# Regrouping of the peeled and looped trips over adjacency chunks and query pairs, with one arrival semaphore for the resident tiles and a later split of the last stationary group

A Trainium2 kernel in raw Bass, reviewed for correctness before it was run.

## The reference

~~~python
import numpy as np
import jax
import jax.numpy as jnp
def _softmax(x, axis=-1):
    return jax.nn.softmax(x, axis=axis)
def _gelu(x):
    return jax.nn.gelu(x, approximate=True)
def _silu(x):
    return jax.nn.silu(x)
def _sigmoid(x):
    return jax.nn.sigmoid(x)
def _layernorm(x, axis=-1, eps=1e-05):
    m = jnp.mean(x, axis=axis, keepdims=True)
    v = jnp.var(x, axis=axis, keepdims=True)
    return (x - m) / jnp.sqrt(v + eps)
def _scatter_add(tgt, idx, src, axis=0):
    return tgt.at[idx].add(src)
def _segment_sum(src, seg, n):
    return jax.ops.segment_sum(src, seg, n)
kernel_name = 'mk_adj_resnorm_d4_adj_r2_9172c1'
def setup_inputs(seed: int=0):
    np.random.seed(seed)
    _w = jnp.asarray
    def _rec_inputs():
        import jax
        import jax.numpy as jnp
        _gk = jax.random.key(seed)
        x = -0.000929 + 1 * jax.random.normal(jax.random.fold_in(_gk, 1), (4096, 128), jnp.float32)
        _w = (1.0 + jnp.arange(4096, dtype=jnp.float32)) ** (-0.5)
        _w = _w / _w.mean()
        _pij = jnp.clip(0.00390625 * _w[:, None] * _w[None, :], 0.0, 1.0)
        _a = jax.random.uniform(jax.random.fold_in(_gk, 2), (4096, 4096)) < _pij
        _a = jnp.logical_or(_a, jnp.eye(4096, dtype=bool))
        _af = _a.astype(jnp.float32)
        _af = _af * jax.random.uniform(jax.random.fold_in(_gk, 3), (4096, 4096), jnp.float32, 0.05, 1)
        adj = _af
        return (x, adj)
    x, adj = _rec_inputs()
    def _L0_gnn_setup():
        import jax, jax.numpy as jnp
        import numpy as np
        N = 4096
        F_IN = 128
        F_OUT = 128
        key = jax.random.key(seed)
        k1, k2, k3, k4, k5 = jax.random.split(key, 5)
        x = jax.random.normal(k1, (N, F_IN), dtype=jnp.float32)
        adj = jax.random.uniform(k2, (N, N), dtype=jnp.float32)
        kernel = jax.random.normal(k3, (F_IN, F_OUT), dtype=jnp.float32) * 0.05
        bias = jax.random.normal(k4, (F_OUT,), dtype=jnp.float32) * 0.05
        beta = jax.random.uniform(k5, (N,), dtype=jnp.float32)
        return {'x': x, 'adj': adj, 'kernel': kernel, 'bias': bias, 'beta': beta}
    _L0_gnn_all = _L0_gnn_setup()
    _L0_gnn_in = {k: v for k, v in _L0_gnn_all.items() if k in ('kernel', 'bias', 'beta')}
    del _L0_gnn_all
    def _L1_gnn_setup():
        import jax, jax.numpy as jnp
        import numpy as np
        N, D_IN, F1, F2, D_OUT = (5000, 128, 20, 20, 128)
        def _gcn(h, adj, W, b):
            return adj @ (h @ W) + b
        key = jax.random.key(seed)
        ks = jax.random.split(key, 8)
        x = jax.random.normal(ks[0], (N, D_IN), dtype=jnp.float32)
        adj = jax.random.uniform(ks[1], (N, N), dtype=jnp.float32)
        def glorot(k, fi, fo):
            s = 1.0 / np.sqrt(fi)
            return jax.random.uniform(k, (fi, fo), dtype=jnp.float32, minval=-s, maxval=s)
        W1 = glorot(ks[2], D_IN, F1)
        b1 = jnp.zeros((F1,), jnp.float32)
        W2 = glorot(ks[3], F1, F2)
        b2 = jnp.zeros((F2,), jnp.float32)
        W3 = glorot(ks[4], F2, D_OUT)
        b3 = jnp.zeros((D_OUT,), jnp.float32)
        return {'x': x, 'adj': adj, 'W1': W1, 'b1': b1, 'W2': W2, 'b2': b2, 'W3': W3, 'b3': b3}
    _L1_gnn_all = _L1_gnn_setup()
    _L1_gnn_in = {k: v for k, v in _L1_gnn_all.items() if k in ('W1', 'b1', 'W2', 'b2', 'W3', 'b3')}
    del _L1_gnn_all
    def _L2_gnn_setup():
        import jax, jax.numpy as jnp
        import numpy as np
        OVERFLOW_MARGIN = 1e-08
        N, D, OUT = (4096, 128, 128)
        key = jax.random.key(seed)
        k1, k2, k3 = jax.random.split(key, 3)
        values = jax.random.normal(k1, (N, D), dtype=jnp.float32)
        adjacency = jax.random.uniform(k2, (N, N), dtype=jnp.float32)
        W = jax.random.normal(k3, (D, OUT), dtype=jnp.float32) * 0.05
        b = jnp.zeros((OUT,), dtype=jnp.float32)
        return {'values': values, 'adjacency': adjacency, 'W': W, 'b': b}
    _L2_gnn_all = _L2_gnn_setup()
    _L2_gnn_in = {k: v for k, v in _L2_gnn_all.items() if k in ('W', 'b')}
    del _L2_gnn_all
    def _L3_gnn_setup():
        import jax, jax.numpy as jnp
        import numpy as np
        N = 4096
        D = 128
        def _xavier(key, shape):
            fan_in, fan_out = shape
            limit = float(np.sqrt(6.0 / (fan_in + fan_out)))
            return jax.random.uniform(key, shape, jnp.float32, -limit, limit)
        key = jax.random.key(seed)
        kH, kA, k1, k2, k3, k4 = jax.random.split(key, 6)
        return {'H': jax.random.normal(kH, (N, D), jnp.float32), 'adj': jax.random.uniform(kA, (N, N), jnp.float32), 'W_l': _xavier(k1, (D, D)), 'W_r': _xavier(k2, (D, D)), 'W_h': _xavier(k3, (D, D)), 'W_g': _xavier(k4, (D, D)), 'gamma': jnp.zeros((1,), jnp.float32)}
    _L3_gnn_all = _L3_gnn_setup()
    _L3_gnn_in = {k: v for k, v in _L3_gnn_all.items() if k in ('W_l', 'W_r', 'W_h', 'W_g', 'gamma')}
    del _L3_gnn_all
    return {'x': x, 'adj': adj, 'L0_gnn_kernel': _L0_gnn_in['kernel'], 'L0_gnn_bias': _L0_gnn_in['bias'], 'L0_gnn_beta': _L0_gnn_in['beta'], 'L1_gnn_W1': _L1_gnn_in['W1'], 'L1_gnn_b1': _L1_gnn_in['b1'], 'L1_gnn_W2': _L1_gnn_in['W2'], 'L1_gnn_b2': _L1_gnn_in['b2'], 'L1_gnn_W3': _L1_gnn_in['W3'], 'L1_gnn_b3': _L1_gnn_in['b3'], 'L2_gnn_W': _L2_gnn_in['W'], 'L2_gnn_b': _L2_gnn_in['b'], 'L3_gnn_W_l': _L3_gnn_in['W_l'], 'L3_gnn_W_r': _L3_gnn_in['W_r'], 'L3_gnn_W_h': _L3_gnn_in['W_h'], 'L3_gnn_W_g': _L3_gnn_in['W_g'], 'L3_gnn_gamma': _L3_gnn_in['gamma']}
def reference(x, adj, L0_gnn_kernel, L0_gnn_bias, L0_gnn_beta, L1_gnn_W1, L1_gnn_b1, L1_gnn_W2, L1_gnn_b2, L1_gnn_W3, L1_gnn_b3, L2_gnn_W, L2_gnn_b, L3_gnn_W_l, L3_gnn_W_r, L3_gnn_W_h, L3_gnn_W_g, L3_gnn_gamma):
    import jax
    import jax.numpy as jnp
    def _L0_gnn_ref(x, adj, kernel, bias, beta):
        import jax, jax.numpy as jnp
        import numpy as np
        N = 4096
        F_IN = 128
        F_OUT = 128
        inv_deg = 1.0 / (jnp.sum(adj, axis=1) + beta)
        agg = adj @ x + beta[:, None] * x
        out = inv_deg[:, None] * agg @ kernel + bias
        return out
    def _L1_gnn_ref(x, adj, W1, b1, W2, b2, W3, b3):
        import jax, jax.numpy as jnp
        import numpy as np
        N, D_IN, F1, F2, D_OUT = (5000, 128, 20, 20, 128)
        def _gcn(h, adj, W, b):
            return adj @ (h @ W) + b
        h = jax.nn.relu(_gcn(x, adj, W1, b1))
        h = jax.nn.relu(_gcn(h, adj, W2, b2))
        h = jax.nn.relu(_gcn(h, adj, W3, b3))
        return jax.nn.relu(h + x)
    def _L2_gnn_ref(values, adjacency, W, b):
        import jax, jax.numpy as jnp
        import numpy as np
        OVERFLOW_MARGIN = 1e-08
        N, D, OUT = (4096, 128, 128)
        fc_sc = values @ W + b
        d = jnp.sum(adjacency, axis=1)
        d_inv_sqrt = 1.0 / (jnp.sqrt(d) + OVERFLOW_MARGIN)
        laplacian = adjacency * d_inv_sqrt[:, None] * d_inv_sqrt[None, :]
        return laplacian @ fc_sc
    def _L3_gnn_ref(H, adj, W_l, W_r, W_h, W_g, gamma):
        import jax, jax.numpy as jnp
        import numpy as np
        N = 4096
        D = 128
        def _xavier(key, shape):
            fan_in, fan_out = shape
            limit = float(np.sqrt(6.0 / (fan_in + fan_out)))
            return jax.random.uniform(key, shape, jnp.float32, -limit, limit)
        H_l = H @ W_l
        H_r = H @ W_r
        S = H_l @ H_r.T
        beta = jax.nn.softmax(S, axis=-1)
        B = beta @ H
        O = B @ W_h @ W_g
        return adj @ H + gamma * O
    x = _layernorm(x + _L0_gnn_ref(x, adj, L0_gnn_kernel, L0_gnn_bias, L0_gnn_beta), axis=-1)
    x = _layernorm(x + _L1_gnn_ref(x, adj, L1_gnn_W1, L1_gnn_b1, L1_gnn_W2, L1_gnn_b2, L1_gnn_W3, L1_gnn_b3), axis=-1)
    x = _layernorm(x + _L2_gnn_ref(x, adj, L2_gnn_W, L2_gnn_b), axis=-1)
    x = _layernorm(x + _L3_gnn_ref(x, adj, L3_gnn_W_l, L3_gnn_W_r, L3_gnn_W_h, L3_gnn_W_g, L3_gnn_gamma), axis=-1)
    return x
_drawn_inputs = setup_inputs
def setup_inputs(seed=0):
    import zlib
    import numpy as np
    out = dict(_drawn_inputs(seed))
    spreads = {'L1_gnn_b1': (0.0, 0.1),
     'L1_gnn_b2': (0.0, 0.8),
     'L1_gnn_b3': (0.0, 0.8),
     'L2_gnn_b': (0.0, 0.1)}
    factors = {'L0_gnn_beta': 8.0}
    for name, (base, spread) in spreads.items():
        noise = np.random.default_rng([zlib.crc32(name.encode()), seed]).standard_normal(out[name].shape)
        drawn = base * np.exp(spread * noise) if base else spread * noise
        out[name] = jnp.asarray(drawn.astype(out[name].dtype))
    for name, factor in factors.items():
        out[name] = (out[name] * factor).astype(out[name].dtype)
    return out
~~~

## The kernel before

This version passed the check below.

Parts that the change does not touch are left out, as marked.

~~~python
from contextlib import ExitStack
import numpy as np
import concourse.bass as bass
from concourse import mybir
F32 = mybir.dt.float32
F32R = mybir.dt.float32r
ALU = mybir.AluOpType
ACT = mybir.ActivationFunctionType
AX_X = mybir.AxisListType.X
P = 128
N = 4096
D = 128
H = 20
NB = N // P
CB = 4
CW = CB * P
NC = NB // CB
GB = 4
NG = NB // GB
NS = NG - 1
TW = GB * CW
NSWEEP = 6
NARROW = (1, 2, 3)
RAW = 4
EPS = 1e-5
SQRT_GUARD = 1e-8
QB = 2
QW = QB * P
NQ = NB // QB
NSTEP = NB // 2
EQ = 4
EW = N // EQ
STAGES = {
# ... lines 34 to 41 left out
def build(nc, adj_t, x_in, beta_in, ident_in, comb_in, w, out):
    with ExitStack() as ctx:
        def sb(name, shape, dt=F32, on=ctx):
            return on.enter_context(nc.sbuf_tensor(name, shape, dt))
        def bank(name):
            return ctx.enter_context(nc.psum_tensor(name, [P, CW], F32))
# ... lines 48 to 72 left out
        with ExitStack() as swp:
            resident = sb("resident", [P, NC * TW], F32, swp)
            raw = sb("raw", [P, RAW, TW], F32, swp)
            t_hi = sb("t_hi", [P, 2, TW], F32R, swp)
            t_lo = sb("t_lo", [P, 2, TW], F32R, swp)
            at = sb("at", [P, CW], F32, swp)
            xt = sb("xt", [P, CW], F32, swp)
# ... lines 80 to 94 left out
            mx = [sb(f"mx{i}", [P, QB * NC], F32, att) for i in range(2)]
            mxr = sb("mxr", [P, QB], F32, att)
            nm = [sb(f"nm{i}", [P, QB], F32, att) for i in range(2)]
            ls = [sb(f"ls{i}", [P, QB * EQ], F32, att) for i in range(2)]
            lsum, lrec, lg = (sb(n, [P, QB], F32, att) for n in ("lsum", "lrec", "lg"))
            stats_a = sb("stats_a", [P, QB, 6], F32, att)
            mv_a = sb("mv_a", [P, QB, 2], F32, att)
            ve_a, std_a, rstd_a, nmr_a = (sb(n, [P, NB], F32, att) for n in ("ve_a", "std_a", "rstd_a", "nmr_a"))
        acc = [bank("acc0"), bank("acc1")]
        rs = [bank("rs0"), bank("rs1")]
        e0, e1, e2, e3 = (bank(f"e{i}") for i in range(4))
        def sem(name):
            return ctx.enter_context(nc.semaphore(name))
        past_wait = sem("past_wait")
        const_in, memset_done, out_done = sem("const_in"), sem("memset_done"), sem("out_done")
        x_in0, x_in1 = sem("x_in0"), sem("x_in1")
        raw_in = [sem(f"raw_in{i}") for i in range(RAW)]
        res_in = [sem(f"res_in{i}") for i in range(2)]
        hi_done, lo_done, pe_tile, pe_acc = sem("hi_done"), sem("lo_done"), sem("pe_tile"), sem("pe_acc")
        st_hi_done, st_lo_done = sem("st_hi_done"), sem("st_lo_done")
        S = {k: sem(f"s_{k}") for k in STAGES}
        (k_mm, k_hi_done, k_lo_done, q_mm, q_hi_done, q_lo_done, s_mm, s_copied, max_done, negmax,
         exped, t_mm, ph_done, pl_done, pv_mm, bt_done, oh_mm, ct_done, og_mm, lsum_done, lrec_done,
         lg_done, o1_done, o2_done, sa_done, ga_done, mva_done, fin_ve, fin_std, fin_rc, fin_nmr,
         fin_x) = (sem(n) for n in (
            "k_mm k_hi_done k_lo_done q_mm q_hi_done q_lo_done s_mm s_copied max_done negmax "
            "exped t_mm ph_done pl_done pv_mm bt_done oh_mm ct_done og_mm lsum_done lrec_done "
            "lg_done o1_done o2_done sa_done ga_done mva_done fin_ve fin_std fin_rc fin_nmr fin_x").split())
        def cols(t, c, width=CW):
            return t[:, c * width:(c + 1) * width] if isinstance(c, int) else t[:, bass.ds(c * width, width)]
        def blocks(ap, n=CB):
            return ap.rearrange("p (b f) -> p b f", b=n)
        def spread(ap, n=CB, width=D):
            return ap.unsqueeze(2).broadcast_to([P, n, width])
        def over_blocks(ap, n=CB):
            return ap.unsqueeze(1).broadcast_to([P, n, D])
        def chunks(eng, step):
            for s in range(NSWEEP):
                step(s, 0, 0, 0)
                with eng.Fori(0, (NC - 2) // 2) as i:
                    step(s, i * 2 + 1, 1, i)
                    step(s, i * 2 + 2, 0, i + 1)
                step(s, NC - 1, 1, NC // 2 - 1)
        def first(c):
            return isinstance(c, int) and c == 0
        def before(s, c):
            return (s - 1, NC - 1) if first(c) else (s, c - 1)
        def tile_no(s, c, g):
            return c * NS + (s * NC * NS + g)
        def landed(s, c, g):
            per = (NS - 1 - g % RAW) // RAW + 1
            return c * (16 * per) + 16 * (per * NC * s + g // RAW + 1)
        def slot_last(s, c, g):
            return tile_no(s, c, g - RAW) if g >= RAW else tile_no(s, c - 1, g + (NS - 1 - g) // RAW * RAW)
        def group(t, g):
            return t[:, g * GB * D:(g + 1) * GB * D]
        def block_of(t, b):
            return t[:, b * D:(b + 1) * D]
        def pairs(eng, pair):
            pair(0, 0, True, False)
            with eng.Fori(0, (NQ - 4) // 2) as i:
                pair(i * 2 + 1, 1, False, False)
                pair(i * 2 + 2, 0, False, False)
            pair(NQ - 3, 1, False, False)
            pair(NQ - 2, 0, False, False)
            pair(NQ - 1, 1, False, True)
        SUB = [[0, 1], [2, 3]] + [[k + 2] for k in range(2, NSTEP - 2)] + [[], []]
        half = NB * D // 2
        consts = [(ident, ident_in), (comb, comb_in), (k0, w["L0_gnn_kernel"]), (w1, w["L1_gnn_W1"]),
                  (w2, w["L1_gnn_W2"]), (w3[0:H, :], w["L1_gnn_W3"]), (w3[H:2 * H, :], w["L1_gnn_W3"]),
                  (w_l2, w["L2_gnn_W"]), (w_q, w["L3_gnn_W_l"]), (w_k, w["L3_gnn_W_r"]),
                  (w_h, w["L3_gnn_W_h"]), (w_g, w["L3_gnn_W_g"]),
                  (b1, w["L1_gnn_b1"].rearrange("(h a) -> h a", a=1)),
                  (b2, w["L1_gnn_b2"].rearrange("(h a) -> h a", a=1)),
                  (bias0, w["L0_gnn_bias"].partition_broadcast(P)),
                  (bias3, w["L1_gnn_b3"].partition_broadcast(P)),
                  (bias_l2, w["L2_gnn_b"].partition_broadcast(P)),
                  (gamma, w["L3_gnn_gamma"].partition_broadcast(P)), (beta, beta_in)]
        n_const = 16 * len(consts)
        def alone(eng):
            eng.sem_inc(past_wait, 1)
        def source(s):
            return x if s in (0, 5) else v
        def wait_source(eng, s, g):
            if s == 0:
                eng.wait_ge(x_in0 if g < NG // 2 else x_in1, 16)
            elif s in (1, 2, 3):
                eng.wait_ge(S["uw"], done("uw", s - 1, g))
            elif s == 4:
                eng.wait_ge(S["vw"], done("vw", 3, g))
            else:
                eng.wait_ge(S["xw"], done("xw", 4, g))
        block = ctx.enter_context(nc.Block())
        @block.sync
        def _(sp):
            def tile(c, g):
                if isinstance(c, int):
                    return adj_t[c * NG + g]
                return adj_t[bass.ds(c * NG + g, 1)].rearrange("a p n -> (a p) n")
            def step(s, c, par, k):
                for g in range(NS):
                    if not (s == 0 and first(c) and g < RAW):
                        sp.wait_ge(lo_done, slot_last(s, c, g) + 1)
                    sp.dma_start(raw[:, g % RAW, :], tile(c, g)).then_inc(raw_in[g % RAW], 16)
                if s == 0:
                    sp.wait_ge(res_in[par], k * 16)
                    sp.dma_start(cols(resident, c, TW), tile(c, NG - 1)).then_inc(res_in[par], 16)
            sp.dma_start(x[:, :half], x_in[:, :half]).then_inc(x_in0, 16)
            sp.dma_start(x[:, half:], x_in[:, half:]).then_inc(x_in1, 16)
            chunks(sp, step)
            for n in range(4):
                sp.wait_ge(fin_x, n + 1)
                sp.dma_start(cols(out, n, NB * D // 4), cols(v, n, NB * D // 4)).then_inc(out_done, 16)
            sp.wait_ge(out_done, 64)
        @block.gpsimd
        def _(pool):
            nc.gpsimd.memset(v[:], 0.0).then_inc(memset_done, 1)
            pool.wait_ge(const_in, n_const)
            pool.wait_ge(x_in0, 16)
            pool.wait_ge(x_in1, 16)
            def keep_old_x(s, c):
                if s == 5:
                    if first(c):
                        pool.wait_ge(S["resid"], done("resid", 4, NC - 1))
                    else:
                        pool.wait_ge(S["xfin"], done("xfin", 5, c) - 1)
                        pool.wait_ge(S["mm1"], done("mm1", 5, c) - 1)
                    pool.wait_ge(S["xw"], done("xw", 4, NC - 1))
                else:
                    if not (s == 0 and first(c)):
                        pool.wait_ge(S["resid"], done("resid", s, c) - 1)
                        pool.wait_ge(S["xw"], done("xw", s, c) - 1)
                alone(pool)
                if s == 0:
                    nc.gpsimd.tensor_tensor(blocks(xb[:, :]), blocks(cols(x, c)), over_blocks(bias0[:, :]),
                                            ALU.add).then_inc(S["xb"], 1)
                else:
                    nc.gpsimd.tensor_copy(xb[:, :], cols(x, c)).then_inc(S["xb"], 1)
            def step(s, c, par, k):
                has_before = not (s == 0 and first(c))
                ps, pc = before(s, c)
                if has_before and ps in STAGES["xb"]:
                    keep_old_x(ps, pc)
                if s == 0:
                    if not first(c):
                        pool.wait_ge(pe_acc, c)
                        alone(pool)
                    nc.gpsimd.tensor_tensor(blocks(bx[:, :]), blocks(cols(x, c)), spread(cols(beta, c, CB)),
                                            ALU.mult).then_inc(S["bx"], 1)
                if has_before and ps in STAGES["xw"]:
                    pool.wait_ge(S["norm"], done("norm", ps, pc))
                    alone(pool)
                    nc.gpsimd.tensor_copy(cols(x, pc), xn[:, :]).then_inc(S["xw"], 1)
            chunks(pool, step)
            keep_old_x(5, NC - 1)
        @block.scalar
        def _(act):
            for dst, src in consts:
                act.dma_start(dst[:, :], src).then_inc(const_in, 16)
            def stationary_hi(s, g):
                if s > 0 and g < NS:
                    act.wait_ge(pe_tile, tile_no(s - 1, NC - 1, g) + 1)
                wait_source(act, s, g)
                nc.scalar.activation(group(st_hi, g), group(source(s), g), ACT.Copy).then_inc(st_hi_done, 1)
            def evacuate(s, c, par):
                act.wait_ge(pe_acc, c + (NC * s + 1))
                if not (s == 0 and first(c)):
                    act.wait_ge(S["mm1"], done("mm1", s, c) - 1)
                rows = slice(0, 2 * H if s in NARROW else P)
# ... lines 264 to 266 left out
            def second(s, c):
# ... lines 268 to 274 left out
                elif s == 5:
                    act.wait_ge(S["mm1"], done("mm1", s, c))
                    nc.scalar.activation(cols(v, c), e2[:, :], ACT.Copy).then_inc(S["ht"], 1)
            def deviation(s, c):
                if s in STAGES["std"]:
                    act.wait_ge(S["var"], done("var", s, c))
                    nc.scalar.activation(std[:, :], ve[:, :], ACT.Sqrt).then_inc(S["std"], 1)
            def normalise(s, c):
                if s in STAGES["norm"]:
                    act.wait_ge(S["rstd"], done("rstd", s, c))
                    if not (s == 0 and first(c)):
                        act.wait_ge(S["xw"], done("xw", s, c) - 1)
                    for b in range(CB):
# ... lines 288 to 290 left out
            def transposed(s, c):
                if s in STAGES["xt"]:
                    act.wait_ge(S["tx"], done("tx", s, c))
                    if not (s == 0 and first(c)):
                        act.wait_ge(S["mu"], done("mu", s, c) - 1)
                    nc.scalar.activation(xt[:, :], e2[:, :], ACT.Copy).then_inc(S["xt"], 1)
            def next_h(s, c):
                if s in STAGES["uw"]:
                    if s == 0:
                        act.wait_ge(S["mu"], done("mu", s, c))
                        if first(c):
                            act.wait_ge(memset_done, 1)
                    else:
                        act.wait_ge(S["mm2"], done("mm2", s, c))
                    nc.scalar.activation(blocks(cols(v, c))[:, :, 0:H],
                                         e3[:, 0:CB * H].rearrange("p (b h) -> p b h", b=CB),
                                         ACT.Copy).then_inc(S["uw"], 1)
            def step(s, c, par, k):
                has_before = not (s == 0 and first(c))
                ps, pc = before(s, c)
                if s == 5 and isinstance(c, int) and c == NC - 1:
                    stationary_hi(s, NG - 1)
                for g in range(NS):
                    if first(c):
                        stationary_hi(s, g)
                    act.wait_ge(raw_in[g % RAW], landed(s, c, g))
                    if not (s == 0 and first(c) and g < 2):
                        act.wait_ge(pe_tile, tile_no(s, c, g) - 1)
                    nc.scalar.activation(t_hi[:, (par + g) % 2, :], raw[:, g % RAW, :],
                                         ACT.Copy).then_inc(hi_done, 1)
                    if has_before and g == 1:
                        evacuate(ps, pc, 1 - par)
                    if has_before and g == 2:
                        second(ps, pc)
                    if has_before and g == 3:
                        deviation(ps, pc)
                    if has_before and g == 4:
                        normalise(ps, pc)
                    if has_before and g == 6:
                        transposed(ps, pc)
                        next_h(ps, pc)
            chunks(act, step)
            evacuate(5, NC - 1, 1)
            second(5, NC - 1)
            def keys_hi(c, e, n):
                act.wait_ge(k_mm, n + 1)
                nc.scalar.activation(cols(k_hi, c), e[:, :], ACT.Copy).then_inc(k_hi_done, 1)
            with act.Fori(0, NC // 2) as i:
                keys_hi(i * 2, e2, i * 2)
                keys_hi(i * 2 + 1, e3, i * 2 + 1)
            def query_hi(q):
                act.wait_ge(q_mm, q + 1)
                nc.scalar.activation(q_hi[:, :], e0[:, QW:2 * QW], ACT.Copy).then_inc(q_hi_done, 1)
            def exponent(q, par, rb, j):
                if j == 0 and rb == 0 and not (isinstance(q, int) and q < 2):
                    act.wait_ge(lsum_done, q - 1)
                if j == 0:
                    act.wait_ge(negmax, q * 2 + (rb + 1))
                part = pb[par][:, rb, j * EW:(j + 1) * EW]
                nc.scalar.activation(part, part, ACT.Exp, bias=nm[par][:, rb:rb + 1],
                                     accum_out=ls[par][:, rb * EQ + j:rb * EQ + j + 1]).then_inc(exped, 1)
            def pair(q, par, is_first, is_last):
                for k in range(NSTEP):
                    act.wait_ge(t_mm, q * NSTEP + (k + 1))
# ... lines 355 to 359 left out
                    if not is_first and k == 1:
                        act.wait_ge(pv_mm, q * NSTEP)
                        if not (isinstance(q, int) and q < 2):
                            act.wait_ge(oh_mm, q - 1)
                        nc.scalar.activation(bt[:, :], acc[1 - par][:, 0:QW], ACT.Copy).then_inc(bt_done, 1)
# ... lines 365 to 367 left out
                    if not is_last and 7 <= k < 7 + EQ:
                        exponent(q + 1, 1 - par, 0, k - 7)
                    if not is_last and k == 15 and not (isinstance(q, int) and q + 2 >= NQ):
                        query_hi(q + 2)
                    if not is_last and k in (14, 15):
# ... lines 373 to 378 left out
            exponent(0, 0, 1, 1)
            pairs(act, pair)
            act.wait_ge(pv_mm, NQ * NSTEP)
            act.wait_ge(oh_mm, NQ - 1)
            nc.scalar.activation(bt[:, :], acc[1][:, 0:QW], ACT.Copy).then_inc(bt_done, 1)
            act.wait_ge(oh_mm, NQ)
            nc.scalar.activation(ct[:, :], e0[:, 0:QW], ACT.Copy).then_inc(ct_done, 1)
            act.wait_ge(fin_ve, 1)
            nc.scalar.activation(std_a[:, :], ve_a[:, :], ACT.Sqrt).then_inc(fin_std, 1)
        @block.vector
        def _(dve):
            nc.vector.memset(ones_f[:, :], 1.0).then_inc(memset_done, 1)
            nc.vector.memset(ones_r[:, :].bitcast(F32), 1.0).then_inc(memset_done, 1)
            dve.wait_ge(const_in, n_const)
            def stationary_lo(s, g, n):
                dve.wait_ge(st_hi_done, n + 1)
                if s in NARROW:
# ... lines 396 to 401 left out
            def degrees(s, c):
                dve.wait_ge(S["sq"], done("sq", s, c))
                nc.vector.tensor_tensor(deg[:, :], e1[:, 0:CB], cols(beta, c, CB), ALU.add).then_inc(S["deg"], 1)
                nc.vector.tensor_scalar(dg2[:, :], sq[:, :], SQRT_GUARD, None, ALU.add).then_inc(S["dg2"], 1)
                dve.wait_ge(S["deg"], done("deg", s, c))
                nc.vector.reciprocal(inv[:, :], deg[:, :]).then_inc(S["inv"], 1)
                dve.wait_ge(S["dg2"], done("dg2", s, c))
                nc.vector.reciprocal(cols(dinv, c, CB), dg2[:, :]).then_inc(S["dinv0"], 1)
            def residual(s, c):
                if s in STAGES["resid"]:
                    dve.wait_ge(S["mm1"], done("mm1", s, c))
                    if not (s == 0 and first(c)):
                        dve.wait_ge(S["norm"], done("norm", s, c) - 1)
                    if s == 0:
# ... lines 416 to 422 left out
                    else:
                        nc.vector.tensor_tensor(blocks(xs[:, :]), blocks(e0[:, :]), spread(cols(dinv, c, CB)),
                                                ALU.mult).then_inc(S["t1"], 1)
                    dve.wait_ge(S["t1"], done("t1", s, c))
# ... lines 427 to 446 left out
                elif s == 5:
                    dve.wait_ge(S["mm1"], done("mm1", s, c))
                    dve.wait_ge(S["xb"], done("xb", s, c))
                    nc.vector.tensor_tensor(cols(x, c), e0[:, :], xb[:, :], ALU.add).then_inc(S["xfin"], 1)
            def scales(s, c):
                if s in STAGES["rc"]:
                    dve.wait_ge(S["std"], done("std", s, c))
                    nc.vector.reciprocal(rstd[:, :], std[:, :]).then_inc(S["rc"], 1)
                    dve.wait_ge(S["rc"], done("rc", s, c))
                    nc.vector.scalar_tensor_tensor(out=nmr[:, :], in0=mv[:, :, 0], scalar=-1.0, in1=rstd[:, :],
                                                   op0=ALU.mult, op1=ALU.mult).then_inc(S["rstd"], 1)
            def laplacian_h(s, c):
                if s == 3:
                    dve.wait_ge(S["mu"], done("mu", s, c))
                    nc.vector.tensor_tensor(blocks(xs[:, :]), blocks(e3[:, :]), over_blocks(bias_l2[:, :]),
                                            ALU.add).then_inc(S["vt"], 1)
                    dve.wait_ge(S["vt"], done("vt", s, c))
                    nc.vector.tensor_tensor(blocks(cols(v, c)), blocks(xs[:, :]), spread(cols(dinv, c, CB)),
                                            ALU.mult).then_inc(S["vw"], 1)
            def step(s, c, par, k):
                has_before = not (s == 0 and first(c))
                ps, pc = before(s, c)
                if s == 5 and isinstance(c, int) and c == NC - 1:
                    stationary_lo(s, NG - 1, NSWEEP * NS)
                for g in range(NS):
                    if first(c):
                        stationary_lo(s, g, s * NS + g)
                    dve.wait_ge(hi_done, tile_no(s, c, g) + 1)
                    nc.vector.tensor_tensor(t_lo[:, (par + g) % 2, :], raw[:, g % RAW, :],
                                            t_hi[:, (par + g) % 2, :].bitcast(F32),
                                            ALU.subtract).then_inc(lo_done, 1)
                    if has_before and g == 2:
                        residual(ps, pc)
                    if has_before and g == 3:
                        scales(ps, pc)
                    if has_before and g == 6:
                        laplacian_h(ps, pc)
            chunks(dve, step)
            residual(5, NC - 1)
            def keys_lo(c, e, n):
                dve.wait_ge(k_hi_done, n + 1)
                nc.vector.tensor_tensor(cols(k_lo, c), e[:, :], cols(k_hi, c).bitcast(F32),
                                        ALU.subtract).then_inc(k_lo_done, 1)
            with dve.Fori(0, NC // 2) as i:
                keys_lo(i * 2, e2, i * 2)
                keys_lo(i * 2 + 1, e3, i * 2 + 1)
            def query_lo(q):
                dve.wait_ge(q_hi_done, q + 1)
                nc.vector.tensor_tensor(q_lo[:, :], e0[:, QW:2 * QW], q_hi[:, :].bitcast(F32),
                                        ALU.subtract).then_inc(q_lo_done, 1)
            def scores(q, par, u):
                rb, j = divmod(u, NC)
                dve.wait_ge(s_mm, q * (QB * NC) + (u + 1))
                nc.vector.tensor_scalar(pb[par][:, rb, j * CW:(j + 1) * CW], rs[u % 2][:, :], 1.0, None, ALU.mult,
                                        ALU.max, accum_out=mx[par][:, u:u + 1]).then_inc(s_copied, 1)
                if j == NC - 1:
# ... lines 503 to 508 left out
            def finish(q, par):
# ... lines 510 to 520 left out
                dve.wait_ge(o1_done, q + 1)
                nc.vector.tensor_tensor(cols(x, q, QW), o_s[:, :], cols(x, q, QW), ALU.add).then_inc(o2_done, 1)
                dve.wait_ge(o2_done, q + 1)
                for b in range(QB):
                    i = nc.vector.bn_stats(stats_a[:, b, :], cols(x, q * QB + b, D))
                i.then_inc(sa_done, 1)
                dve.wait_ge(sa_done, q + 1)
# ... lines 528 to 531 left out
                dve.wait_ge(ga_done, q + 1)
                nc.vector.tensor_copy(cols(mv_all, q, 2 * QB), mv_a[:, :, :].rearrange("p b t -> p (b t)")).then_inc(
                    mva_done, 1)
            def pair(q, par, is_first, is_last):
                for k in range(NSTEP):
                    dve.wait_ge(ph_done, q * NSTEP + (k + 1))
# ... lines 538 to 542 left out
                    if not is_first and k == 6:
                        finish(q - 1, 1 - par)
                    if not is_last and k == 15 and not (isinstance(q, int) and q + 2 >= NQ):
                        query_lo(q + 2)
            query_lo(0)
            for u in range(QB * NC):
                scores(0, 0, u)
            query_lo(1)
            pairs(dve, pair)
            finish(NQ - 1, 1)
            dve.wait_ge(mva_done, NQ)
            mva = mv_all[:, :].rearrange("p (b t) -> p b t", t=2)
            nc.vector.tensor_scalar(ve_a[:, :], mva[:, :, 1], EPS, None, ALU.add).then_inc(fin_ve, 1)
# ... lines 556 to 567 left out
        def _(pe):
# ... lines 569 to 571 left out
            def epilogue_1(s, c, par):
# ... lines 573 to 586 left out
                else:
                    if s == 4:
                        pe.wait_ge(S["t1"], done("t1", 4, c) - 1)
                    elif first(c):
                        pe.wait_ge(S["t1"], done("t1", 4, NC - 1))
                    else:
# ... lines 593 to 596 left out
                    if s == 5:
                        if not first(c):
                            pe.wait_ge(S["ht"], done("ht", 5, c) - 1)
                        pe.wait_ge(S["xb"], done("xb", 5, c))
# ... lines 601 to 616 left out
                        i = mm(e2[:, b * D:(b + 1) * D], block_of(xn, b), ident[:, :], is_transpose=True,
                               start=True, stop=True)
                    i.then_inc(S["tx"], 1)
            def epilogue_4(s, c):
                if s in (0, 3):
                    pe.wait_ge(S["xt"], done("xt", s, c))
                    if s == 0 and not first(c):
                        pe.wait_ge(S["uw"], done("uw", 0, c) - 1)
                    if s == 3:
                        if first(c):
                            pe.wait_ge(S["uw"], done("uw", 2, NC - 1))
                        else:
                            pe.wait_ge(S["vt"], done("vt", 3, c) - 1)
                    wide, rhs = (H, w1) if s == 0 else (D, w_l2)
                    for b in range(CB):
                        i = mm(e3[:, b * wide:(b + 1) * wide], block_of(xt, b), rhs[:, :], start=True, stop=True)
                    i.then_inc(S["mu"], 1)
            def step(s, c, par, k):
                has_before = not (s == 0 and first(c))
                ps, pc = before(s, c)
                a, r = acc[par], rs[par]
                if not (s == 0 and isinstance(c, int) and c < 2):
                    pe.wait_ge(S["at"], done("at", s, c) - 2)
                    if s == 0:
                        pe.wait_ge(S["rs"], done("rs", s, c) - 2)
                for g in range(NS):
                    hi, lo = t_hi[:, (par + g) % 2, :], t_lo[:, (par + g) % 2, :]
                    if first(c):
                        pe.wait_ge(st_lo_done, s * NS + g + 1)
                    pe.wait_ge(hi_done, tile_no(s, c, g) + 1)
                    for j in range(GB):
                        b, m = g * GB + j, slice(j * CW, (j + 1) * CW)
                        mm(a[:, :], block_of(st_hi, b), hi[:, m], start=(b == 0), stop=False)
                        if s not in NARROW:
                            mm(a[:, :], block_of(st_lo, b), hi[:, m], start=False, stop=False)
                        if s == 0:
                            mm(r[:, :], ones_r[:, :], hi[:, m], start=(b == 0), stop=False)
                    pe.wait_ge(lo_done, tile_no(s, c, g) + 1)
                    for j in range(GB):
                        b, m = g * GB + j, slice(j * CW, (j + 1) * CW)
                        if s == 0:
                            mm(r[:, :], ones_r[:, :], lo[:, m], start=False, stop=False)
                        i = mm(a[:, :], block_of(st_hi, b), lo[:, m], start=False, stop=False)
                    i.then_inc(pe_tile, 1)
                    if has_before and g == 0:
                        epilogue_1(ps, pc, 1 - par)
                    if has_before and g == 2:
                        epilogue_2(ps, pc)
                    if has_before and g == 4:
                        epilogue_3(ps, pc)
                    if has_before and g == 6:
                        epilogue_4(ps, pc)
                if first(c):
                    wait_source(pe, s, NG - 1)
                if s == 0:
                    pe.wait_ge(res_in[par], k * 16 + 16)
                    pe.wait_ge(S["bx"], done("bx", 0, c))
                    for b in range(CB):
                        mm(a[:, b * D:(b + 1) * D], block_of(bx, b), ident[:, :], start=False, stop=False)
                tile = cols(resident, c, TW)
                for j in range(GB):
                    b, m = NS * GB + j, slice(j * CW, (j + 1) * CW)
                    if isinstance(c, int):
                        moving = resident[:, c * TW + j * CW:c * TW + (j + 1) * CW]
                    else:
                        moving = resident[:, bass.ds(c * TW + j * CW, CW)]
                    if s == 0:
                        mm(r[:, :], ones_f[:, :], moving, start=False, stop=(j == GB - 1))
                    i = mm(a[:, :], block_of(source(s), b), moving, start=False, stop=(j == GB - 1))
                i.then_inc(pe_acc, 1)
            chunks(pe, step)
            epilogue_1(5, NC - 1, 1)
            pe.wait_ge(S["ht"], done("ht", 5, NC - 1))
            pe.wait_ge(st_lo_done, NSWEEP * NS + 1)
            def keys(c, e, n):
                if not isinstance(n, int):
                    pe.wait_ge(k_lo_done, n - 1)
                mm(e[:, :], w_k[:, :], cols(v, c), start=True, stop=True).then_inc(k_mm, 1)
            keys(0, e2, 0)
            keys(1, e3, 1)
# ... lines 697 to 700 left out
            def query(q):
                if isinstance(q, int) and q == 0:
                    pe.wait_ge(S["xfin"], done("xfin", 5, NC - 1))
                elif isinstance(q, int) and q == 1:
                    pe.wait_ge(q_lo_done, 1)
                elif not (isinstance(q, int) and q == 2):
                    pe.wait_ge(ct_done, q - 2)
                mm(e0[:, QW:2 * QW], w_q[:, :], cols(v, q, QW), start=True, stop=True).then_inc(q_mm, 1)
            def scores(q, u):
                rb, j = divmod(u, NC)
                if u == 0:
                    pe.wait_ge(q_lo_done, q + 1)
                if not (isinstance(q, int) and q == 0 and u < 2):
                    pe.wait_ge(s_copied, q * (QB * NC) + (u - 1))
                qh, ql = block_of(q_hi, rb), block_of(q_lo, rb)
                kh, kl = cols(k_hi, j), cols(k_lo, j)
                mm(rs[u % 2][:, :], qh, kh, start=True, stop=False)
                mm(rs[u % 2][:, :], qh, kl, start=False, stop=False)
                mm(rs[u % 2][:, :], ql, kh, start=False, stop=True).then_inc(s_mm, 1)
            def weighted(q, par, k):
                pe.wait_ge(pl_done, q * NSTEP + (k + 1))
                if k == 0 and not (isinstance(q, int) and q < 2):
                    pe.wait_ge(bt_done, q - 1)
                o = acc[par][:, 0:QW]
                for u in range(2):
                    b = 2 * k + u
                    ph, pl = p_hi[:, k % 2, u * QW:(u + 1) * QW], p_lo[:, k % 2, u * QW:(u + 1) * QW]
                    mm(o, block_of(st_hi, b), ph, start=(b == 0), stop=False)
                    mm(o, block_of(st_hi, b), pl, start=False, stop=False)
                    i = mm(o, block_of(st_lo, b), ph, start=False, stop=(b == NB - 1))
                i.then_inc(pv_mm, 1)
            def out_h(q):
                pe.wait_ge(bt_done, q + 1)
                mm(e0[:, 0:QW], w_h[:, :], bt[:, :], start=True, stop=True).then_inc(oh_mm, 1)
            def out_g(q):
                pe.wait_ge(ct_done, q + 1)
                if not (isinstance(q, int) and q == 0):
                    pe.wait_ge(o1_done, q)
                for b in range(QB):
                    i = mm(e1[:, b * D:(b + 1) * D], block_of(ct, b), w_g[:, :], start=True, stop=True)
                i.then_inc(og_mm, 1)
            def pair(q, par, is_first, is_last):
                for k in range(NSTEP):
                    if k % 4 == 0:
# ... lines 745 to 763 left out
                    if not is_first and k == 5:
                        out_g(q - 1)
                    if not is_last and k == 14 and not (isinstance(q, int) and q + 2 >= NQ):
                        query(q + 2)
            query(0)
            for u in range(QB * NC):
                scores(0, u)
            query(1)
            pairs(pe, pair)
            weighted(NQ - 1, 1, NSTEP - 1)
            out_h(NQ - 1)
            out_g(NQ - 1)
INPUTS = ["beta", "L0_gnn_kernel", "L0_gnn_bias", "L1_gnn_W1", "L1_gnn_b1", "L1_gnn_W2", "L1_gnn_b2", "L1_gnn_W3",
          "L1_gnn_b3", "L2_gnn_W", "L2_gnn_b", "L3_gnn_W_l", "L3_gnn_W_r", "L3_gnn_W_h", "L3_gnn_W_g",
          "L3_gnn_gamma"]
def kernel(**inputs):
    import concourse.bacc as bacc
    from concourse.bass_utils import run_bass_kernel_spmd
    nc = bacc.Bacc("TRN2", target_bir_lowering=False, num_devices=1, dynamic_dma_scratch_size=1024)
    adj = np.asarray(inputs["adj"]).reshape(P, NC, CB, P, NG, GB).transpose(1, 4, 3, 5, 2, 0)
    arrays = {
        "adj": np.ascontiguousarray(adj).reshape(NC * NG, P, TW),
        "x": np.ascontiguousarray(inputs["x"]).reshape(P, NB * D),
        "beta": np.ascontiguousarray(inputs["L0_gnn_beta"]).reshape(P, NB),
# ... lines 788 to 792 left out
    aps = {k: nc.dram_tensor(f"in_{k}", a.shape, F32, kind="ExternalInput").ap() for k, a in arrays.items()}
    out = nc.dram_tensor("out", (P, NB * D), F32, kind="ExternalOutput").ap()
# ... lines 795 to 798 left out
~~~

## The change

The chunk and query loops now peel their first two trips, so each `Fori` body handles an even trip followed by an odd one and no separate final chunk is needed. `step` then takes only the sweep, chunk and parity, and the resident-tile loads count on a single semaphore indexed directly by chunk. The high and low parts of the last stationary group, which attention needs, are formed once after the sixth sweep instead of inside its last step.

~~~diff
--- before.py
+++ after.py
@@ -108,9 +108,9 @@
         past_wait = sem("past_wait")
         const_in, memset_done, out_done = sem("const_in"), sem("memset_done"), sem("out_done")
         x_in0, x_in1 = sem("x_in0"), sem("x_in1")
         raw_in = [sem(f"raw_in{i}") for i in range(RAW)]
-        res_in = [sem(f"res_in{i}") for i in range(2)]
+        res_in = sem("res_in")
         hi_done, lo_done, pe_tile, pe_acc = sem("hi_done"), sem("lo_done"), sem("pe_tile"), sem("pe_acc")
         st_hi_done, st_lo_done = sem("st_hi_done"), sem("st_lo_done")
         S = {k: sem(f"s_{k}") for k in STAGES}
         (k_mm, k_hi_done, k_lo_done, q_mm, q_hi_done, q_lo_done, s_mm, s_copied, max_done, negmax,
@@ -129,13 +129,13 @@
         def over_blocks(ap, n=CB):
             return ap.unsqueeze(1).broadcast_to([P, n, D])
         def chunks(eng, step):
             for s in range(NSWEEP):
-                step(s, 0, 0, 0)
+                step(s, 0, 0)
+                step(s, 1, 1)
                 with eng.Fori(0, (NC - 2) // 2) as i:
-                    step(s, i * 2 + 1, 1, i)
-                    step(s, i * 2 + 2, 0, i + 1)
-                step(s, NC - 1, 1, NC // 2 - 1)
+                    step(s, i * 2 + 2, 0)
+                    step(s, i * 2 + 3, 1)
         def first(c):
             return isinstance(c, int) and c == 0
         def before(s, c):
             return (s - 1, NC - 1) if first(c) else (s, c - 1)
@@ -151,12 +151,12 @@
         def block_of(t, b):
             return t[:, b * D:(b + 1) * D]
         def pairs(eng, pair):
             pair(0, 0, True, False)
+            pair(1, 1, False, False)
             with eng.Fori(0, (NQ - 4) // 2) as i:
-                pair(i * 2 + 1, 1, False, False)
                 pair(i * 2 + 2, 0, False, False)
-            pair(NQ - 3, 1, False, False)
+                pair(i * 2 + 3, 1, False, False)
             pair(NQ - 2, 0, False, False)
             pair(NQ - 1, 1, False, True)
         SUB = [[0, 1], [2, 3]] + [[k + 2] for k in range(2, NSTEP - 2)] + [[], []]
         half = NB * D // 2
@@ -190,16 +190,17 @@
             def tile(c, g):
                 if isinstance(c, int):
                     return adj_t[c * NG + g]
                 return adj_t[bass.ds(c * NG + g, 1)].rearrange("a p n -> (a p) n")
-            def step(s, c, par, k):
+            def step(s, c, par):
                 for g in range(NS):
                     if not (s == 0 and first(c) and g < RAW):
                         sp.wait_ge(lo_done, slot_last(s, c, g) + 1)
                     sp.dma_start(raw[:, g % RAW, :], tile(c, g)).then_inc(raw_in[g % RAW], 16)
                 if s == 0:
-                    sp.wait_ge(res_in[par], k * 16)
-                    sp.dma_start(cols(resident, c, TW), tile(c, NG - 1)).then_inc(res_in[par], 16)
+                    if not first(c):
+                        sp.wait_ge(res_in, c * 16)
+                    sp.dma_start(cols(resident, c, TW), tile(c, NG - 1)).then_inc(res_in, 16)
             sp.dma_start(x[:, :half], x_in[:, :half]).then_inc(x_in0, 16)
             sp.dma_start(x[:, half:], x_in[:, half:]).then_inc(x_in1, 16)
             chunks(sp, step)
             for n in range(4):
@@ -229,9 +230,9 @@
                     nc.gpsimd.tensor_tensor(blocks(xb[:, :]), blocks(cols(x, c)), over_blocks(bias0[:, :]),
                                             ALU.add).then_inc(S["xb"], 1)
                 else:
                     nc.gpsimd.tensor_copy(xb[:, :], cols(x, c)).then_inc(S["xb"], 1)
-            def step(s, c, par, k):
+            def step(s, c, par):
                 has_before = not (s == 0 and first(c))
                 ps, pc = before(s, c)
                 if has_before and ps in STAGES["xb"]:
                     keep_old_x(ps, pc)
@@ -304,13 +305,11 @@
                         act.wait_ge(S["mm2"], done("mm2", s, c))
                     nc.scalar.activation(blocks(cols(v, c))[:, :, 0:H],
                                          e3[:, 0:CB * H].rearrange("p (b h) -> p b h", b=CB),
                                          ACT.Copy).then_inc(S["uw"], 1)
-            def step(s, c, par, k):
+            def step(s, c, par):
                 has_before = not (s == 0 and first(c))
                 ps, pc = before(s, c)
-                if s == 5 and isinstance(c, int) and c == NC - 1:
-                    stationary_hi(s, NG - 1)
                 for g in range(NS):
                     if first(c):
                         stationary_hi(s, g)
                     act.wait_ge(raw_in[g % RAW], landed(s, c, g))
@@ -329,8 +328,9 @@
                     if has_before and g == 6:
                         transposed(ps, pc)
                         next_h(ps, pc)
             chunks(act, step)
+            stationary_hi(5, NG - 1)
             evacuate(5, NC - 1, 1)
             second(5, NC - 1)
             def keys_hi(c, e, n):
                 act.wait_ge(k_mm, n + 1)
@@ -462,13 +462,11 @@
                                             ALU.add).then_inc(S["vt"], 1)
                     dve.wait_ge(S["vt"], done("vt", s, c))
                     nc.vector.tensor_tensor(blocks(cols(v, c)), blocks(xs[:, :]), spread(cols(dinv, c, CB)),
                                             ALU.mult).then_inc(S["vw"], 1)
-            def step(s, c, par, k):
+            def step(s, c, par):
                 has_before = not (s == 0 and first(c))
                 ps, pc = before(s, c)
-                if s == 5 and isinstance(c, int) and c == NC - 1:
-                    stationary_lo(s, NG - 1, NSWEEP * NS)
                 for g in range(NS):
                     if first(c):
                         stationary_lo(s, g, s * NS + g)
                     dve.wait_ge(hi_done, tile_no(s, c, g) + 1)
@@ -481,8 +479,9 @@
                         scales(ps, pc)
                     if has_before and g == 6:
                         laplacian_h(ps, pc)
             chunks(dve, step)
+            stationary_lo(5, NG - 1, NSWEEP * NS)
             residual(5, NC - 1)
             def keys_lo(c, e, n):
                 dve.wait_ge(k_hi_done, n + 1)
                 nc.vector.tensor_tensor(cols(k_lo, c), e[:, :], cols(k_hi, c).bitcast(F32),
@@ -630,9 +629,9 @@
                     wide, rhs = (H, w1) if s == 0 else (D, w_l2)
                     for b in range(CB):
                         i = mm(e3[:, b * wide:(b + 1) * wide], block_of(xt, b), rhs[:, :], start=True, stop=True)
                     i.then_inc(S["mu"], 1)
-            def step(s, c, par, k):
+            def step(s, c, par):
                 has_before = not (s == 0 and first(c))
                 ps, pc = before(s, c)
                 a, r = acc[par], rs[par]
                 if not (s == 0 and isinstance(c, int) and c < 2):
@@ -668,9 +667,9 @@
                         epilogue_4(ps, pc)
                 if first(c):
                     wait_source(pe, s, NG - 1)
                 if s == 0:
-                    pe.wait_ge(res_in[par], k * 16 + 16)
+                    pe.wait_ge(res_in, c * 16 + 16)
                     pe.wait_ge(S["bx"], done("bx", 0, c))
                     for b in range(CB):
                         mm(a[:, b * D:(b + 1) * D], block_of(bx, b), ident[:, :], start=False, stop=False)
                 tile = cols(resident, c, TW)
~~~

## The check

The check is the build for the chip, then a run in the instruction-level simulator with its race detector on. The run must end, and the outputs must be finite and agree with the reference within bounds. The ways it can end:

A. it passes
B. a data race: two accesses to the same memory (SBUF, PSUM or DRAM) that nothing orders, a PSUM bank conflict among them
C. a semaphore race: a wait that different increments can meet, or an increment or clear that is not ordered with a wait and can change what the wait sees
D. deadlock or hang: instructions wait on each other for ever, whether the build finds the cycle, the simulator stops, or the run times out
E. NaN or inf turns up in an output or on the way
F. wrong values: finite, but they differ from the reference by more than the check allows
G. a read of memory that was never written or still holds another tile's data, or an access out of bounds
H. the build refuses the kernel: no space, an operand or instruction that the hardware rules do not allow, or a check of the builder such as low-precision accumulation
I. the chip stops the program with an error

## The review, before the run

**Trip coverage.** NC is 8 and NQ is 16.
- `chunks` emits 0 and 1, then three loop trips giving (2,3), (4,5), (6,7). Even chunks take par 0 and odd chunks par 1, so `(par + g) % 2` still alternates the t_hi and t_lo slots over seven tiles per chunk.
- `pairs` emits 0 and 1, then six trips giving 2 to 13, then 14 and 15. The largest dynamic query is `query(q + 2)` with q = 13, which gives 15. The largest dynamic tile index is 7*8+7 = 63 of 64. Both are in range.

**`res_in`.** SP waits `c * 16` before load c, so loads 0 to c-1 have landed and only one load is in flight on this semaphore. Any value between 16c and 16c+16 can come only from load c, so PE's `c * 16 + 16` names exactly that load. The earlier load needs nothing further from SP, so the wait cannot block for ever. The final count is 128.

**Last stationary group.** Group 7 of `x` is the same range as chunk 7, which `residual(5, NC - 1)` overwrites.
- ACT reads it in `stationary_hi(5, NG - 1)`. DVE waits `st_hi_done` >= 43 in `stationary_lo`, reads `x`, and only then runs `residual`. ACT's read is ordered by the semaphore and DVE's own read by program order.
- PE's direct reads of this group end before `pe_acc`, and `residual` waits `mm1(5,7)`, which follows.
- PE does not use st_hi or st_lo group 7 in the sweeps, since they cover b < 28. Before keys and attention it waits `st_lo_done` for `NSWEEP * NS + 1` = 43.
- The increments are 42 from the sweeps plus one. ACT reaches this before `evacuate(5, 7)` and needs only `xw(4,7)`, so there is no cycle.

**`first(pc)` is now true.** Chunk 1 is an int, so `before(s, 1)` returns int 0 and `first` holds inside the epilogues. Previously this value was symbolic, and those branches were never taken for chunk 0.
- Sweep 0: the skipped waits (`resid`, `mm1`, `norm`, `xw`, `mu`, `uw`) were all for zero.
- `keep_old_x(5, 0)` waits `resid(4,7)` and `xw(4,7)`. This covers DVE's last read of `xb`.
- `epilogue_1(5, 0)` waits `t1(4,7)` before writing e0, and `epilogue_4(3, 0)` waits `uw(2,7)` before writing e3.
- PE has passed `wait_source(pe, s, NG - 1)` at the end of step (s,0), so the previous sweep's dependent epilogue has drained.

**`memset_done`.** `next_h(0, 0)` now executes `act.wait_ge(memset_done, 1)`. Pool increments this semaphore once and DVE twice, so the value 1 alone does not identify the memset of `v`. ACT has first waited `mu(0,0)`. Those matmuls follow PE's use of both ones tensors, and PE's start-up wait must cover all three memsets. That wait is in lines not shown. If it is for 3, every increment precedes ACT's wait, and the write to `v` is ordered.

**Attention edges.**
- In pair 1, `bt` skips `oh_mm` and `weighted` skips `bt_done`. Both waits were for zero, and this is the first use of `bt` and of acc[1] in attention.
- `out_g(0)` skips `o1_done`, also zero before.
- `exponent(2)` in pair 1 waits `lsum_done` >= 1, and `query(3)` waits `ct_done` >= 1.
- Pair 13 is now symbolic and still issues query 15. Pair 14 is an int and issues none.

**Other waits.** `slot_last`, `landed`, `tile_no(...) - 1` and `done("at") - 2` have the same values for int 1 as for symbolic 1. The int test `c < 2` skips only the zero wait.

**Shapes and numerics.** Operand shapes, dtypes, accumulation flags and summation order are untouched. The alternating acc and rs banks keep their parity.

**Least trusted place.** It is the newly live first-chunk branches, chiefly the `memset_done` wait, along with the epilogue lines not shown. The visible ordering closes each one found, apart from the `memset_done` wait, which rests on PE's start-up wait.

A 87%, B 3%, C 4%, D 2%, E 0.5%, F 1.5%, G 0.5%, H 1%, I 0.5%.

Forecast: A

## The result

The version failed with a data race.

~~~text
RaceCondition: Single-core race (core 0)
WRITE(x) without proper synchronization with prior op READ(x) which is DVE instruction #756, but this WRITE is only synchronized with DVE instructions through #755.
Prior Instruction I-4540 : DVE TensorTensor wait:S[st_hi_done]>=43 out=[dt.float32r@st_lo_set+3584:[[4096, 128], [1, 512]]] in=[dt.float32@x_set+3584:[[4096, 128], [1, 512]], dt.float32@st_hi_set+3584:[[4096, 128], [1, 512]]] op=AluOpType.subtract  update:S[st_lo_done]++1
Current Instruction I-4543 : DVE TensorTensor wait:S[s_xb]>=32 out=[dt.float32@x_set+3584:[[4096, 128], [1, 512]]] in=[dt.float32@e0_set:[[512, 128], [1, 512]], dt.float32@xb_set:[[512, 128], [1, 512]]] op=AluOpType.add  update:S[s_xfin]++1
~~~

## The repair

A later version passed the same check. Against the failing version:

~~~diff
--- before.py
+++ after.py
@@ -475,18 +475,19 @@
                                             ALU.subtract).then_inc(lo_done, 1)
                     if has_before and g == 2:
                         residual(ps, pc)
                     if has_before and g == 3:
                         scales(ps, pc)
                     if has_before and g == 6:
                         laplacian_h(ps, pc)
             chunks(dve, step)
             stationary_lo(5, NG - 1, NSWEEP * NS)
+            dve.wait_ge(st_lo_done, NSWEEP * NS + 1)
             residual(5, NC - 1)
             def keys_lo(c, e, n):
                 dve.wait_ge(k_hi_done, n + 1)
                 nc.vector.tensor_tensor(cols(k_lo, c), e[:, :], cols(k_hi, c).bitcast(F32),
                                         ALU.subtract).then_inc(k_lo_done, 1)
             with dve.Fori(0, NC // 2) as i:
                 keys_lo(i * 2, e2, i * 2)
                 keys_lo(i * 2 + 1, e3, i * 2 + 1)
             def query_lo(q):
~~~

## Why

**The two instructions.** The regrouping makes chunk 7 a symbolic trip, `step(s, i * 2 + 3, 1)`. The old test `isinstance(c, int) and c == NC - 1` could therefore no longer fire inside `step`, and the split of the last group moved behind the loops. DVE now executes, back to back:

`stationary_lo(5, NG - 1, NSWEEP * NS)`
`residual(5, NC - 1)`

The first reads group 7 of `x`, which starts at 7*4*128 = 3584. The second writes `cols(x, c)` with c = 7, which starts at 7*512 = 3584. Both accesses cover the same 512 columns, and the message prints `x_set+3584` for both.

The prior instruction waits `S[st_hi_done]>=43`, that is 6*7 + 1, and increments `st_lo_done`. The current one is the `ALU.add` in `residual`, which increments `xfin`.

**What orders them.** Before its write, `residual` waits only for `mm1(5,7)` and `xb(5,7)`. Neither depends on the completion of the split. PE reaches `mm1(5,7)` in the epilogue after the loops, and its wait `pe.wait_ge(st_lo_done, NSWEEP * NS + 1)` stands after that epilogue. Pool's `keep_old_x` waits for `xfin`, `mm1` and `xw`, never for `st_lo_done`.

The last DVE completion that flows back is the t_lo subtraction for tile 6 of chunk 7. PE waits for it through `lo_done` before it increments `pe_acc`. In code order that subtraction stands directly before the split, because `laplacian_h` emits nothing at sweep 5. This fits the message: synchronised "through #755", while the read is #756. The checker did not accept program order on DVE as completion of the read.

**Why the earlier version passed.** There the split stood at the head of step (5,7), ahead of seven t_lo subtractions. PE waited for their `lo_done`, then finished chunk 7, and the `mm1` that followed came back to DVE. A wait that covers a later DVE instruction covered the earlier split too. Moving the split behind the last `lo_done` removed that unwritten edge.

**The repair.** It adds one line, `dve.wait_ge(st_lo_done, NSWEEP * NS + 1)`. The sweeps give 42 increments and this split gives the 43rd, so the value 43 can come only from its completion. DVE then writes `x` only after the read has ended, which is a real ordering and not a silencing of the check. It cannot block, because the split needs only `st_hi_done`. ACT increments that in `stationary_hi` before its `evacuate(5, NC - 1, 1)`.

The rest of the change needed no repair, although the new peeling is why the split moved. The single `res_in`, the new peeling in `chunks` and `pairs`, and the branches made live by `first(pc)` all stand in the passing version.

**Not settled.** The epilogue lines between `pe_acc` and `mm1` are partly left out, so that chain is read from its visible ends. Whether the simulated values would have been right without the wait was not run.

## On a chip

Harm on a chip is not shown. The skill's page "VectorE: DVE Perf Modes" reports that unsynchronised back-to-back Vector instructions gave stale data for a read after a write, but it reports no measurement of a write after a read, which is the case here. If the write did overtake the read, the low part of group 7 would be formed from the new `x` and attention would use wrong values.

## The review in hindsight

The review found the right pair of accesses, and it said that group 7 is the range `residual(5, NC - 1)` overwrites. It then closed the place with "ACT's read is ordered by the semaphore and DVE's own read by program order." Program order on DVE was taken as completion without a check.

The code argues against that assumption. DVE waits on its own semaphores between dependent steps, for example `dve.wait_ge(S["deg"], done("deg", s, c))` and `dve.wait_ge(o2_done, q + 1)`.

Following `st_lo_done` to its waiters would have shown the gap. After the split the visible waiter is PE, behind the epilogue that produces `mm1(5,7)`, so nothing that `residual` waits for includes it. The review quoted that PE wait for the later readers of st_lo, but did not ask whether it came before DVE's write.

The review's least trusted place, the first-chunk branches, was sound for this check.

## What to carry to other kernels

When an instruction moves later in a queue, list which later completions on that engine used to carry its own completion to others, and check that one still does. Two Vector instructions that touch the same bytes, at least one of them writing, a read followed by a write included, need a semaphore path from the first's completion to the second's start, or an explicit drain between them, because this checker did not count program order on that engine. A call moved behind the last increment of a running counter loses the ordering of its completion that came through that counter; look for a wait on its own increment ahead of each access that relied on it.
